# A change to a kernel

A Trainium2 kernel in raw Bass for eight cores. Each change is traced through the code before it is run; then its result is given, and at the end why.

## The inputs

From the reference program:

~~~python
kernel_name = 'mk_adj_resnorm_d2_adj_256_128d64'
~~~

The reference program's inputs, by name, type and shape, before any split over the cores:

~~~text
x: float32 [8, 2048, 256]
adj: int32 [2048, 2048]
L0_gnn_Wq: float32 [256, 256]
L0_gnn_bq: float32 [256]
L0_gnn_Wk: float32 [256, 256]
L0_gnn_bk: float32 [256]
L0_gnn_Wv: float32 [256, 256]
L0_gnn_bv: float32 [256]
L0_gnn_Wo: float32 [256, 256]
L0_gnn_bo: float32 [256]
L0_gnn_gamma: float32 [256]
L0_gnn_beta: float32 [256]
L1_gnn_W: float32 [256, 256]
L1_gnn_a: float32 [4, 128]
~~~

## The kernel

This version passes the check below. Parts that the changes do not touch are left out, as marked.

~~~python
from contextlib import ExitStack
import concourse.bass as bass
from concourse import mybir
ALU = mybir.AluOpType
ACT = mybir.ActivationFunctionType
AX = mybir.AxisListType
F32 = mybir.dt.float32
F16 = mybir.dt.float16
BF16 = mybir.dt.bfloat16
I32 = mybir.dt.int32
CORES = 8
P = 128
N, F = 2048, 256
H, D = 4, 64
CHUNK = 256
NC = N // CHUNK
NT = N // P
GROUP = 512
NG = N // GROUP
GT = GROUP // P
FT = F // P
DV = D + 1
DX = 2 * DV
HALF = N // 2
HT = HALF // P
CLIP = 80.0
EPS = 1e-5
SHIFT0 = 5.84
SHIFT1 = 8.3177661667
STEP = float(2 ** 30)
UNITS = NG * NC * H
PER_G = NC * H
STEPS = NG * NC
CTX_LAG, DEN_LAG, ADD_LAG = 4, 4, 5
PROBS, LOWS = 5, 4
LOW_EVERY = 8
SLOTS = 3
PIECES = 2 * H
PT = NT // 2
DMA = 16
def unit(k):
    return k // PER_G, k % PER_G // H, k % H
def adds_until(k):
    g, c, h = unit(k)
    return g * (PER_G - H) + ((c - 1) * H + h + 1 if c else 0)
def low_by_vector(k):
    return k % LOW_EVERY == LOW_EVERY - 1 or k == UNITS - 1
def lows(k):
    by_vector = sum(low_by_vector(i) for i in range(k + 1))
    return by_vector, k + 1 - by_vector
def piece(p, jt):
    if p < EARLY and jt < PT:
        return p
    h = PASSES[p][0]
    return W_PIECES.index((h, jt // PT, h))
def wide(p, jt):
    if p < H:
        return jt % 2 == 0 or p < EARLY and jt < PT
    return p >= LAST - 1 or jt % 2 == 0 or jt in (5, 11)
def narrow_before(m):
    return sum(not wide(p, jt) for p, jt in SEQ[:m])
def side_jobs():
    jobs = [(("V", 0, 0), 0, 1), (("V", 0, 1), 1, 1)]
# ... lines 64 to 67 left out
    for g in range(1, NG):
# ... lines 69 to 79 left out
        jobs += [(job, PER_G * g + u, n) for job, u, n in sorted(at, key=lambda a: a[1])]
    return jobs
FIRST_JOBS = [("Q", 0, 0), ("K", 0, 0), ("Q", 0, 1), ("K", 0, 1)]
SIDE_JOBS = side_jobs()
DRAIN_JOBS = [("T2", NG - 2, 0), ("T2", NG - 2, 1)]
NORM_JOBS = [("T1", NG - 1, 0), ("T1", NG - 1, 1), ("Wo", NG - 1, 0), ("Wo", NG - 1, 1)]
FILL_JOBS = [("AB", NG - 2, 0), ("Wh", NG - 2, 0), ("Wh", NG - 2, 1), ("AT", NG - 2, 0)]
LAST_JOBS = [("T2", NG - 1, 0), ("T2", NG - 1, 1), ("AB", NG - 1, 0), ("max", 0, 0), ("max", 1, 0),
             ("Wh", NG - 1, 0), ("Wh", NG - 1, 1), ("AT", NG - 1, 0)]
ORDER = FIRST_JOBS + [job for job, _, _ in SIDE_JOBS] + DRAIN_JOBS + NORM_JOBS + FILL_JOBS + LAST_JOBS
JOB = {job: i for i, job in enumerate(ORDER)}
PIECE_AT = {u + i: (job, i, n) for job, u, n in SIDE_JOBS for i in range(n)}
ENDED_AT = {u + n - 1: job for job, u, n in SIDE_JOBS}
SIDE = 6
PASSES = ([(0, 0, HT), (1, 0, HT), (0, HT, HT), (1, HT, HT), (2, 0, HT), (3, 0, HT), (2, HT, HT)] +
          [(H - 1, t, GT) for t in range(HT, NT, GT)])
LAST = len(PASSES) - 1
LOADS = LAST
EARLY = 2
SEQ = ([(p, jt) for p in range(EARLY) for jt in range(PT)] + [(p, jt) for p in range(EARLY) for jt in range(PT, NT)] +
       [(p, jt) for p in range(EARLY, len(PASSES)) for jt in range(NT)])
M_AT = {tile: m for m, tile in enumerate(SEQ)}
SCALE_AT = {M_AT[p, NT - 1] + 4: p for p in range(LAST)}
W_PIECES = [(0, 0, 2), (1, 0, 3), (0, 1, 0), (1, 1, 1), (0, 0, 0), (1, 0, 1), (2, 0, 2), (2, 1, 2), (3, 0, 3), (3, 1, 3)]
BY_VECTOR = (2, 3)
W_HIGH_AT = {19 + 8 * i: 4 + i for i in range(len(W_PIECES) - 4)}
ELU_AT = {(4, 5): 0, (4, 9): 1, (4, 13): 2, (5, 6): 3, (5, 12): 4, (6, 6): 5, (7, 9): 6, (8, 9): 7}
PROJECTED = ("Q", "K", "V")
PROJECTIONS = [job for job in ORDER if job[0] in PROJECTED]
QK = [job for job in PROJECTIONS if job[0] != "V"]
TURNS = [job for job in ORDER if job[0] in ("T1", "T2")]
def build(nc, xT, x, adjT, WqT, WkT, WvT, WoT, bq, bk, bv, bo, gamma, beta, W1, a1, out):
    with ExitStack() as ctx:
        def sb(name, shape, dt):
            return ctx.enter_context(nc.sbuf_tensor(name, shape, dt))
        def sem(name):
            return ctx.enter_context(nc.semaphore(name))
        edge = sb("edge", [P, NT, N], BF16)
        clip_hi = sb("clip_hi", [P, 2, 2, GROUP], BF16)
        adj_in = sb("adj_in", [P, 2, 2, GROUP], I32)
        xt_wh = sb("xt_wh", [P, NT * H * DV], F32)
        xk = sb("xk", [P, 2, GT, F], F32)
        w_t = sb("w_t", [P, 4, FT, F], F32)
# ... lines 123 to 158 left out
        gat_rden = sb("gat_rden", [P, HT], F32)
        sizes = {"q16": 4096, "k16": 4096, "v_hi": NC * H * DV, "v_lo": NC * H * D, "probs": PROBS * 1024, "low": LOWS * 512,
                 "parts": 1024, "ctx": 2048}
        sizes1 = {"w_hi": H * NT * DX // 2, "w_lo": H * NT * DX // 2, "steps": 2 * HALF, "g": 2 * HALF, "n": 2 * HALF,
# ... lines 163 to 168 left out
                place[name] = room[:, at:at + size]
                at += size
        q16 = place["q16"].bitcast(F16).rearrange("p (s k h n) -> p s k h n", s=2, k=2, h=H)
        k16 = place["k16"].bitcast(F16).rearrange("p (c h n) -> p c h n", c=NC, h=H)
        v_hi = place["v_hi"].bitcast(BF16).rearrange("p (c h t d) -> p c h t d", c=NC, h=H, t=2)
        v_lo = place["v_lo"].bitcast(F16).rearrange("p (c h t d) -> p c h t d", c=NC, h=H, t=2)
        probs = place["probs"].rearrange("p (u j n) -> p u j n", u=PROBS, j=2)
        probs_hi = place["probs"].bitcast(BF16).rearrange("p (u j n w) -> p u j n w", u=PROBS, j=2, w=2)[:, :, :, :, 1]
        probs_lo = place["low"].bitcast(F16).rearrange("p (u j n) -> p u j n", u=LOWS, j=2)
        parts = place["parts"].bitcast(F16).rearrange("p (s k n) -> p s k n", s=2, k=2)
        ctx0 = place["ctx"].rearrange("p (s t f) -> p s t f", s=2, t=GT)
        a_all = ctx0[:, 1, 0:2, :].rearrange("p t f -> p (t f)").rearrange("p (h s d) -> p h s d", h=H, s=2)
        wa_prod = ctx0[:, 1, 2:4, :].rearrange("p t (h d) -> p t h d", h=H)
        bv_all = ctx0[:, 1, 0, :].rearrange("p (f n) -> p f n", f=FT)
        x_t = xt_wh[:, 0:NG * FT * GROUP].rearrange("p (g f n) -> p g f n", g=NG, f=FT)
        turned = w_t[:, 1:3, :, :].rearrange("p w t f -> p (w t f)").rearrange("p (f n) -> p f n", f=FT)
        wh = xt_wh[:, :].rearrange("p (t h d) -> p t h d", t=NT, h=H)
        x1_all = xt_wh[:, 0:NT * F].rearrange("p (t f) -> p t f", f=F)
        w_hi = place["w_hi"].bitcast(BF16).rearrange("p (h t d) -> p h t d", h=H, t=NT)
        w_lo = place["w_lo"].bitcast(F16).rearrange("p (h t d) -> p h t d", h=H, t=NT)
        step_bufs = place["steps"].bitcast(BF16).rearrange("p (u n) -> p u n", u=4)
        g_bufs = place["g"].bitcast(BF16).rearrange("p (u n) -> p u n", u=4)
        n_bufs = place["n"].bitcast(BF16).rearrange("p (u n) -> p u n", u=4)
        ctx1 = place["ctx1"].rearrange("p (t f) -> p t f", f=F)
        prod_b = place["prod_b"]
        prod_a = xk[:, :, :, :].rearrange("p s t f -> p (s t f)")[:, 0:PT * DX]
        prod_0 = xt_wh[:, GT * (NG - 2) * H * DV:GT * (NG - 1) * H * DV].rearrange("p (t d) -> p t d", d=DX)
        prods = [b.rearrange("p (t d) -> p t d", d=DX) for b in (prod_a, prod_b)]
        elu_e = w_t[:, :, :, :].rearrange("p w t f -> p (w t f)").rearrange("p (u t d) -> p u t d", u=4, t=HT)
        gat_s = clip_hi[:, :, :, :].rearrange("p s j n -> p (s j n)").bitcast(F32)[:, 0:HT * DV].rearrange(
            "p (t d) -> p t d", d=DV)
        a_bc = adj_in[:, :, :, :].bitcast(F32).rearrange("p s j n -> p s (j n)")
        ps = ctx.enter_context(nc.psum_tensor("ps", [P, 8, 512], F32))
        a_dram = nc.dram_tensor("a_scratch", (NG, H, GROUP), F32, kind="Internal").ap()
        x1_dram = nc.dram_tensor("x1_scratch", (N, F), F32, kind="Internal").ap()
        s_wq = sem("wq_loaded")
        s_wk = sem("wk_loaded")
        s_b = sem("qkv_biases_loaded")
        s_wv = sem("wv_loaded")
        s_wl = sem("other_weights_loaded")
        s_xt = [sem(f"xt_loaded{g}") for g in range(NG)]
        s_xk = [sem(f"x_loaded{i}") for i in range(2)]
        s_adj = [sem(f"adj_loaded{i}") for i in range(2)]
        s_setup = sem("pool_setup")
        s_const = sem("consts_set")
        s_edge = sem("edge_made")
        s_ch = sem("clip_hi_made")
        s_s0 = sem("scores_filled")
        s_cl = sem("scores_clipped")
        s_e0 = sem("probs_made")
        s_lo_v = sem("probs_low_by_vector")
        s_lo_p = sem("probs_low_by_pool")
        s_o0 = sem("ctx_filled")
        s_rd = sem("rden_made")
        s_sc = sem("ctx_scaled")
        s_add = sem("ctx_added")
        s_fill = sem("side_filled")
        s_rs = sem("resid_made")
        s_hi = sem("projection_high_made")
        s_qkl = sem("qk_low_made")
        s_vl = sem("v_low_made")
        s_kst = [sem(f"k_stacked{p}") for p in range(FT)]
        s_qst = [sem(f"q_stacked{p}") for p in range(FT)]
        s_bv = sem("bv_on_all_columns")
        s_bias = sem("biases_made")
        s_diff = sem("beta_less_biases")
        s_wa = sem("wa_made")
        s_tt = sem("turned_copied")
        s_xb = sem("biases_added")
        s_beta = sem("beta_added")
        s_mv = sem("means_and_variances")
        s_nst = sem("norm_factor_steps")
        s_lnf = sem("first_norm_factors")
        s_ln1 = sem("first_norm_applied")
        s_gam = sem("gamma_applied")
        s_z = sem("residual_added")
        s_ln2 = sem("second_norm_factors")
        s_x1 = sem("x1_made")
        s_x1s = sem("x1_stored")
# ... lines 248 to 277 left out
        def bank_of(job):
            return SIDE + JOB[job] % 2
        def copies_until(kind, g):
            return TURNS.index((kind, g, 1)) + 1
        def x1_t(g):
            if g == NG - 1:
                return turned
            return xt_wh[:, (2048, 3072, 3120)[g]:][:, 0:FT * GROUP].rearrange("p (f n) -> p f n", f=FT)
        def used(job):
            kind, g, i = job
            if kind in ("Q", "K"):
                return s_qkl, QK.index(job) + 1
            return {"V": (s_vl, 2 * g + i + 1), "bias": (s_bias, 1),
                    "T1": (s_tt, TURNS.index(job) + 1 if job in TURNS else 0),
                    "T2": (s_tt, TURNS.index(job) + 1 if job in TURNS else 0),
                    "Wo": (s_rs, 2 * g + i + 1), "Wh": (s_whc, 2 * g + i + 1),
                    "AB": (s_ab, g + 1), "AT": (s_ar, g + 1), "max": (s_gv, 2 * g + 2),
                    "early max": (s_ge, 2 * g + 2)}[kind]
        def prod(r):
            return prod_0 if r < EARLY else prods[r % 2]
        def piece_tiles(r):
            h, kh, place_h = W_PIECES[r]
            return slice(PT * kh, PT * kh + PT), h, place_h
        block = ctx.enter_context(nc.Block())
        @block.sync
        def _(sp):
            def load_adj(s):
                g, c = divmod(s, NC)
                if s >= 2:
                    sp.wait_ge(s_edge, s - 1)
                src = adjT[c * CHUNK:(c + 1) * CHUNK, g * GROUP:(g + 1) * GROUP].rearrange("(j p) n -> p j n", p=P)
                sp.dma_start(adj_in[:, s % 2, :, :], src).then_inc(s_adj[s % 2], DMA)
            def load_xt(g):
                src = xT[:, g * GROUP:(g + 1) * GROUP].rearrange("(f p) n -> p f n", p=P)
                sp.dma_start(x_t[:, g, :, :], src).then_inc(s_xt[g], DMA)
            def load_x(g):
                if g >= 2:
                    sp.wait_ge(s_x1s, DMA * (g - 1))
                    sp.wait_ge(s_fill, JOB["T2", g - 2, 1] + 1)
                src = x[g * GROUP:(g + 1) * GROUP, :].rearrange("(t p) f -> p t f", p=P)
                sp.dma_start(xk[:, g % 2, :, :], src).then_inc(s_xk[g % 2], DMA)
            def stack_k(tg, p):
                sp.wait_ge(s_qkl, QK.index(("K", tg, p)) + 1)
                for e in range(2):
                    for k in range(2):
                        sp.dma_start(k16[D * k:D * k + D, 2 * tg:2 * tg + 2, 2 * p + e, :],
                                     parts[D * e:D * e + D, 1, k, :].rearrange("p (c n) -> p c n", c=2)
                                     ).then_inc(s_kst[p], DMA)
            def stack_q(g, p):
                sp.wait_ge(s_qkl, QK.index(("Q", g, p)) + 1)
                if g >= 2:
                    sp.wait_ge(s_s0, PER_G * (g - 1))
                for e in range(2):
                    for k in range(2):
                        sp.dma_start(q16[D * k:D * k + D, g % 2, :, 2 * p + e, :],
                                     parts[D * e:D * e + D, 0, :, :]).then_inc(s_qst[p], DMA)
            def store_a(g):
                sp.wait_ge(s_ar, g + 1)
                sp.dma_start(a_dram[g].rearrange("h (t n) -> (h t) n", t=GT), a_rows[:, :]).then_inc(s_as, DMA)
            def store_x1(g):
                sp.wait_ge(s_x1, g + 1)
                dst = x1_dram[g * GROUP:(g + 1) * GROUP, :].rearrange("(t p) f -> p t f", p=P)
                sp.dma_start(dst, xk[:, g % 2, :, :]).then_inc(s_x1s, DMA)
            sp.dma_start(w_t[:, 0, :, :], WqT.rearrange("(t p) f -> p t f", p=P)).then_inc(s_wq, DMA)
# ... lines 342 to 348 left out
            def load_later(s):
                if s in (0, 1):
                    load_xt(2 + s)
                if s == 2:
                    sp.dma_start(w_t[:, 3, :, :], WoT.rearrange("(t p) f -> p t f", p=P)).then_inc(s_wl, DMA)
                    sp.dma_start(w1[:, :, :], W1.rearrange("(t p) f -> p t f", p=P)).then_inc(s_wl, DMA)
                    sp.dma_start(a_all, a1.rearrange("h (s d) -> h s d", s=2).partition_broadcast(P)).then_inc(s_wl, DMA)
                if s == 3:
                    for t, v in ((gamma_all, gamma), (beta_all, beta), (bias_all, bo)):
                        sp.dma_start(t[:, :], v.partition_broadcast(P)).then_inc(s_wl, DMA)
                if s in (4, 6):
                    load_x(s // 2 - 2)
            for s in range(STEPS):
                g, c = divmod(s, NC)
                if s + 2 < STEPS:
                    load_adj(s + 2)
                if g == 0 and c // 2 + 1 < NG:
# ... lines 366 to 378 left out
            def load_a(i):
                h, t0, _ = PASSES[i]
                half = t0 // HT
                if i >= 2:
                    sp.wait_ge(s_st, M_AT[i - 2, NT - 1] + 1)
                src = a_dram[2 * half:2 * half + 2, h, :].partition_broadcast(P)
                sp.dma_start(a_bc[:, i % 2, :].rearrange("p (g n) -> p g n", g=2), src).then_inc(s_abc[i % 2], DMA)
            store_x1(NG - 2)
            sp.wait_ge(s_edge, STEPS)
            sp.wait_ge(s_as, DMA * 2)
            for i in range(EARLY):
                load_a(i)
            store_a(NG - 2)
            store_x1(NG - 1)
            store_a(NG - 1)
            sp.wait_ge(s_as, DMA * NG)
            for i in range(EARLY, LOADS):
                load_a(i)
                if i == 4:
                    sp.wait_ge(s_x1s, DMA * NG)
                    sp.wait_ge(s_pr, 2 * len(W_PIECES))
                    sp.dma_start(x1_all, x1_dram.rearrange("(t p) f -> p t f", p=P)).then_inc(s_x1l, DMA)
            o = out.rearrange("(t p) f -> p t f", p=P)
            for i in range(NG - 1):
                sp.wait_ge(s_res, i + 1)
                sp.dma_start(o[:, GT * i:GT * i + GT, :], x1_all[:, GT * i:GT * i + GT, :]).then_inc(s_out, DMA)
            for i, done in ((0, (s_resv, 1)), (2, (s_res, NG))):
                sp.wait_ge(*done)
                two = slice(GT * (NG - 1) + i, GT * (NG - 1) + i + 2)
                sp.dma_start(o[:, two, :], x1_all[:, two, :]).then_inc(s_out, DMA)
            sp.wait_ge(s_out, DMA * (NG + 1))
        @block.gpsimd
        def _(pool):
            nc.gpsimd.memset(consts[:, 0:1], SHIFT0).then_inc(s_setup, 1)
            nc.gpsimd.memset(consts[:, 1:2], SHIFT1).then_inc(s_setup, 1)
            nc.gpsimd.memset(consts[:, 2:3], -CLIP).then_inc(s_setup, 1)
            nc.gpsimd.memset(v_hi[:, :, :, :, D:DV].rearrange("p c h t d -> p (c h t) d"), 1.0).then_inc(s_setup, 1)
            nc.gpsimd.memset(ident[:, :], 0.0).then_inc(s_setup, 1)
            nc.gpsimd.memset(ones[:, :], 1.0).then_inc(s_setup, 1)
            pool.wait_ge(s_setup, 6)
            nc.gpsimd.memset(neg_half[:, :], -0.5).then_inc(s_nst, 1)
            nc.gpsimd.affine_select(out=ident[:, :], in_=ident[:, :], compare_op=ALU.not_equal, fill=1.0,
                                    base=0, pattern=[[-1, P]], channel_multiplier=1).then_inc(s_const, 1)
            def low0(k):
                pool.wait_ge(s_e0, k + 1)
                if k >= LOWS:
                    pool.wait_ge(s_o0, k - LOWS + 1)
                nc.gpsimd.tensor_tensor(probs_lo[:, k % LOWS, :, :], probs[:, k % PROBS, :, :], probs_hi[:, k % PROBS, :, :],
                                        ALU.subtract).then_inc(s_lo_p, 1)
            def add_to_x(g, row, i):
                two = slice(2 * i, 2 * i + 2)
                return nc.gpsimd.tensor_tensor(xk[:, g % 2, two, :], xk[:, g % 2, two, :],
                                               row[:, :].unsqueeze(1).to_broadcast([P, 2, F]), ALU.add)
            def add_biases(g, i):
                if g == 0:
                    pool.wait_ge(s_bias, 1)
                pool.wait_ge(s_xk[g % 2], DMA * (g // 2 + 1))
                add_to_x(g, bias_all, i).then_inc(s_xb, 1)
            def add_beta(g, i):
                if g == 0:
                    pool.wait_ge(s_diff, 1)
                pool.wait_ge(s_rs, 2 * g + i + 1)
                add_to_x(g, beta_all, i).then_inc(s_beta, 1)
            def norm_out(g, part, i):
                z = ctx0[:, g % 2, 2 * i:2 * i + 2, :]
                if part == 0:
                    pool.wait_ge(s_ln1, 2 * g + i + 1)
                    nc.gpsimd.tensor_tensor(z, z, gamma_all[:, :].unsqueeze(1).to_broadcast([P, 2, F]),
                                            ALU.mult).then_inc(s_gam, 1)
                else:
                    pool.wait_ge(s_gam, 2 * g + i + 1)
                    pool.wait_ge(s_beta, 2 * g + i + 1)
                    nc.gpsimd.tensor_tensor(z, z, xk[:, g % 2, 2 * i:2 * i + 2, :], ALU.add).then_inc(s_z, 1)
            norms = 0
            def norm_factors(n, ready, at=0):
                nonlocal norms
                norms += 1
                of = slice(at, at + n)
                pool.wait_ge(s_mv, norms)
                nc.gpsimd.tensor_scalar(var[:, of], mv[:, of, 1], EPS, 1.0, ALU.add, ALU.mult).then_inc(s_nst, 1)
                nc.gpsimd.tensor_scalar(neg_mean[:, of], mv[:, of, 0], -1.0, 1.0, ALU.mult, ALU.mult).then_inc(s_nst, 1)
                pool.wait_ge(s_nst, 3 * norms)
                nc.gpsimd.tensor_tensor(rstd[:, of], var[:, of], neg_half[:, of], ALU.pow).then_inc(s_nst, 1)
                pool.wait_ge(s_nst, 3 * norms + 1)
                nc.gpsimd.tensor_tensor(shift[:, of], neg_mean[:, of], rstd[:, of], ALU.mult).then_inc(ready, 1)
            def ones_of_wh(g):
                pool.wait_ge(s_fill, JOB["Wh", g, 0] + 1)
                nc.gpsimd.memset(wh[:, GT * g:GT * g + GT, :, D:DV].rearrange("p t h d -> p (t h) d"),
                                 1.0).then_inc(s_wh1, 1)
            for k in range(UNITS):
# ... lines 469 to 473 left out
                if g >= 1 and u in (15, 27):
                    if u == 15 and g >= 2:
                        pool.wait_ge(s_x1, g - 1)
                    norm_factors(GT, s_lnf if u == 15 else s_ln2)
                if g >= 1 and u in (13, 16):
# ... lines 479 to 485 left out
            def products(r):
                tiles, h, _ = piece_tiles(r)
                if r == 0:
                    pool.wait_ge(s_wh1, NG // 2)
                    pool.wait_ge(s_whc, NG)
                    pool.wait_ge(s_fill, JOB["Wh", NG - 3, 1] + 1)
                    pool.wait_ge(s_xy0, 2)
                    pool.wait_ge(s_y0, 1)
                elif r == 1:
                    pool.wait_ge(s_wlo, 1)
                else:
                    pool.wait_ge(s_wlo, max(r - 1, BY_VECTOR[-1] + 1))
                for i, f in enumerate((gat_x0, gat_y0) if r < EARLY else (gat_x, gat_y)):
                    nc.gpsimd.tensor_tensor(prod(r)[:, :, i * DV:(i + 1) * DV], wh[:, tiles, h, :],
                                            f[:, h, tiles].unsqueeze(2).to_broadcast([P, PT, DV]),
                                            ALU.mult).then_inc(s_pr, 1)
            def products_low(r):
                tiles, _, place_h = piece_tiles(r)
                pool.wait_ge(s_wh, r + 1)
                nc.gpsimd.tensor_tensor(w_lo[:, place_h, tiles, :], prod(r), w_hi[:, place_h, tiles, :],
                                        ALU.subtract).then_inc(s_wlo, 1)
            pool.wait_ge(s_xy0, 2)
            nc.gpsimd.tensor_scalar(gat_y0[:, :, :], gat_y0[:, :, :], -1.0, 0.0, ALU.mult, ALU.add).then_inc(s_y0, 1)
            for r in range(len(W_PIECES)):
# ... lines 510 to 514 left out
                if r == 0:
                    for i in range(2):
                        add_beta(NG - 1, i)
                    pool.wait_ge(s_x1, NG - 1)
                    norm_factors(GT, s_lnf)
                if r == 1:
                    pool.wait_ge(s_wlo, EARLY)
                    ones_of_wh(NG - 2)
                    ones_of_wh(NG - 1)
            pool.wait_ge(s_x1l, DMA)
            nc.gpsimd.tensor_scalar(x1_all, x1_all, 1.0, -1.0, ALU.mult, ALU.add).then_inc(s_x1m, 1)
            norm_factors(HT, s_ln3)
            pool.wait_ge(s_res, 1)
            norm_factors(GT, s_ln3)
            pool.wait_ge(s_res, 2)
            norm_factors(GT, s_ln3, at=GT)
        @block.tensor
        def _(pe):
            def fill(job):
                if JOB[job] >= 2:
                    pe.wait_ge(*used(ORDER[JOB[job] - 2]))
                return ps[:, bank_of(job), :]
            def project(job, i, n):
                kind, g, p = job
                o = fill(job) if i == 0 else ps[:, bank_of(job), :]
                quarters = range(4 * i // n, 4 * (i + 1) // n)
                for q in quarters:
                    f, half = q % 2, q // 2
                    if kind in "QK":
                        cols = slice(half * GROUP // 2, (half + 1) * GROUP // 2)
                        last = nc.tensor.matmul(o[:, cols], w_t[:, "QK".index(kind), f, p * P:p * P + P],
                                                x_t[:, g, f, cols], start=(f == 0), stop=(f == FT - 1))
# ... lines 547 to 552 left out
            def bias(job):
                o = fill(job)
                pe.wait_ge(s_wl, DMA * 6)
                pe.wait_ge(s_bv, 1)
                for f in range(FT):
                    last = nc.tensor.matmul(o[:, 0:F], bv_all[:, f, :], w_t[:, 3, f, :],
                                            start=(f == 0), stop=(f == FT - 1))
                last.then_inc(s_fill, 1)
            def turn(job):
                kind, g, f = job
                o = fill(job)
                if f == 0 and kind == "T1":
                    pe.wait_ge(s_const, 1)
                    pe.wait_ge(s_add, adds_until(PER_G * (g + 1) - 1))
                elif f == 0:
                    pe.wait_ge(s_x1, g + 1)
                src = (ctx0 if kind == "T1" else xk)[:, g % 2, :, :]
                for t in range(GT):
                    last = nc.tensor.transpose(o[:, t * P:t * P + P], src[:, t, f * P:f * P + P], ident[:, :])
                last.then_inc(s_fill, 1)
            def by_tokens(job, i, n):
                kind, g, two = job
                o = fill(job) if i == 0 else ps[:, bank_of(job), :]
                pe.wait_ge(s_tt, copies_until("T1" if kind == "Wo" else "T2", g))
                src = turned if kind == "Wo" else x1_t(g)
# ... lines 578 to 585 left out
            def node_scores(job, i, n):
                g = job[1]
                o = fill(job) if i == 0 else ps[:, bank_of(job), :]
                pe.wait_ge(s_tt, copies_until("T2", g))
                pe.wait_ge(s_wa, 1)
                for t in range(GT * i // n, GT * (i + 1) // n):
                    for f in range(FT):
                        last = nc.tensor.matmul(o[:, t * 2 * H:(t + 1) * 2 * H], x1_t(g)[:, f, t * P:t * P + P],
                                                wa[:, f, :, :], start=(f == 0), stop=(f == FT - 1))
                if i == n - 1:
                    last.then_inc(s_fill, 1)
            def rows_of_a(job):
                o = fill(job)
                pe.wait_ge(s_ab, job[1] + 1)
                nc.tensor.transpose(o[0:H * GT, 0:P], a_group[:, :], ident[:, :]).then_inc(s_fill, 1)
            def maximum(job):
                o = fill(job)
                ready = s_gv if job[0] == "max" else s_ge
                if job[1] == 0:
                    pe.wait_ge(ready, 1)
                    nc.tensor.transpose(o[0:H, 0:P], gat_max[:, :], ident[:, :]).then_inc(s_fill, 1)
                else:
                    pe.wait_ge(ready, 3)
                    nc.tensor.matmul(o[:, 0:H], ones[0:H, :], gat_diag[:, :], start=True,
                                     stop=True).then_inc(s_fill, 1)
            def side(job, i=0, n=1):
                kind = job[0]
                if kind in ("Wo", "Wh"):
                    by_tokens(job, i, n)
                elif kind in PROJECTED:
                    project(job, i, n)
                elif kind == "AB":
                    node_scores(job, i, n)
                else:
                    {"bias": bias, "T1": turn, "T2": turn, "AT": rows_of_a,
                     "max": maximum, "early max": maximum}[kind](job)
            def scores0(k):
# ... lines 623 to 627 left out
                if k >= 2:
                    pe.wait_ge(s_cl, k - 1)
                for j in range(2):
                    for part in range(2):
                        last = nc.tensor.matmul(ps[:, 2 * (k % 2) + j, :], k16[:, c, h, j * P:j * P + P],
                                                q16[:, g % 2, part, h, :], start=(part == 0), stop=(part == 1))
                last.then_inc(s_s0, 1)
# ... lines 635 to 726 left out
        def _(act):
            def filled(job):
                act.wait_ge(s_fill, JOB[job] + 1)
                return ps[:, bank_of(job), :]
            def high(job):
                kind, g, i = job
# ... lines 733 to 743 left out
            def copy_turned(job):
                o = filled(job)
                dst = turned if job[0] == "T1" else x1_t(job[1])
                nc.scalar.activation(dst[:, job[2], :], o, ACT.Copy).then_inc(s_tt, 1)
            def copy_wh(job):
                kind, g, i = job
                o = filled(job)
                nc.scalar.activation(wh[:, GT * g + 2 * i:GT * g + 2 * i + 2, :, 0:D],
                                     o.rearrange("p (t h d) -> p t h d", t=2, h=H), ACT.Copy).then_inc(s_whc, 1)
            def copy_a(job):
                o = filled(job)
                if job[1] >= 1:
                    act.wait_ge(s_as, DMA * job[1])
                nc.scalar.activation(a_rows[:, :], o[0:H * GT, 0:P], ACT.Copy).then_inc(s_ar, 1)
            def side(job):
                use = {"Q": high, "K": high, "V": high, "T1": copy_turned, "T2": copy_turned, "Wh": copy_wh,
                       "AT": copy_a}.get(job[0])
                if use:
                    use(job)
            def exp0(k):
                act.wait_ge(s_cl, k + 1)
                nc.scalar.activation(probs[:, k % PROBS, :, :], probs[:, k % PROBS, :, :], ACT.Exp, scale=0.125,
                                     bias=consts[:, 0:1]).then_inc(s_e0, 1)
            def apply_norm(g, second, t):
                act.wait_ge(s_ln2 if second else s_lnf, g + 1)
                z = ctx0[:, g % 2, t, :]
                return nc.scalar.activation(xk[:, g % 2, t, :] if second else z, z, ACT.Identity,
                                            scale=rstd[:, t:t + 1], bias=shift[:, t:t + 1])
            def post(g, u):
                if u in (19, 20):
                    i = u - 19
                    apply_norm(g, False, 2 * i)
                    apply_norm(g, False, 2 * i + 1).then_inc(s_ln1, 1)
                if u in (31, 32):
                    i = u - 31
                    apply_norm(g, True, 2 * i)
                    last = apply_norm(g, True, 2 * i + 1)
                    if i == 1:
                        last.then_inc(s_x1, 1)
            def scale0(k):
# ... lines 784 to 790 left out
                for t in range(GT):
                    o = ps[:, 4 + k % 2, t * DV:t * DV + D]
                    last = nc.scalar.activation(o if c else ctx0[:, g % 2, t, h * D:h * D + D], o, ACT.Copy,
                                                scale=rden[:, k % 4, t:t + 1])
                last.then_inc(s_sc, 1)
            act.dma_start(w_t[:, 1, :, :], WkT.rearrange("(t p) f -> p t f", p=P)).then_inc(s_wk, DMA)
            for k, v in enumerate((bq, bk, bv)):
                act.dma_start(b_qkv[:, k, :], v).then_inc(s_b, DMA)
            act.dma_start(x_t[:, 1, :, :], xT[:, GROUP:2 * GROUP].rearrange("(f p) n -> p f n", p=P)).then_inc(s_xt[1], DMA)
            act.wait_ge(s_setup, 6)
            act.wait_ge(s_b, 3 * DMA)
# ... lines 802 to 824 left out
            def w_high(r):
                tiles, _, place_h = piece_tiles(r)
                act.wait_ge(s_pr, 2 * r + 2)
                if r >= EARLY and place_h >= H - EARLY:
                    act.wait_ge(s_o1, EARLY * PT)
                nc.scalar.activation(w_hi[:, place_h, tiles, :], prod(r), ACT.Copy).then_inc(s_wh, 1)
            def step(m):
                p, jt = SEQ[m]
                h, t0, n = PASSES[p]
                i = min(p, LOADS - 1)
                if jt == 0:
                    act.wait_ge(s_abc[i % 2], DMA * (i // 2 + 1))
                if m >= 4:
                    act.wait_ge(s_g, m - 3)
                at = t0 % HT * P
                nc.scalar.activation(step_bufs[:, m % 4, 0:n * P], a_bc[:, i % 2, at:at + n * P], ACT.Relu, scale=STEP,
                                     bias=b_step[:, h, jt:jt + 1]).then_inc(s_st, 1)
            def elu_exp(p):
                h, t0, n = PASSES[p]
                act.wait_ge(s_c1, p + 1)
                if p >= 4:
                    act.wait_ge(s_elu, p - 3)
                nc.scalar.activation(elu_e[:, p % 4, 0:n, :], ctx1[:, t0:t0 + n, h * D:h * D + D],
                                     ACT.Exp).then_inc(s_ee, 1)
            def result(t):
                act.wait_ge(s_ln3, max(t // GT, 1))
                done = nc.scalar.activation(x1_all[:, t, :], ctx1[:, t, :], ACT.Identity,
                                            scale=rstd[:, t % HT:t % HT + 1], bias=shift[:, t % HT:t % HT + 1])
                if t % GT == GT - 1:
                    done.then_inc(s_res, 1)
            def fit(p):
                h = PASSES[p][0]
                act.wait_ge(s_o1, (p + 1) * PT)
                act.wait_ge(s_xy, 5)
                for k0, k1, ns in ((0, 2, SLOTS), (2, 3, HT - 2 * SLOTS)):
                    o = ps[:, 3 * p + k0:3 * p + k1, 0:ns * DX].rearrange("p k (s d) -> p k s d", d=DX)
                    for i in range(2):
                        part = o[:, :, :, i * DV:(i + 1) * DV]
                        last = nc.scalar.activation(part, part, ACT.Copy, scale=gat_fit[:, i, h:h + 1])
                last.then_inc(s_fit, 1)
# ... lines 865 to 893 left out
            fit(0)
            step(15)
            w_high(3)
            for m in range(16, len(SEQ)):
                p, jt = SEQ[m]
                step(m)
                if m == 21:
                    side(("AT", NG - 1, 0))
                if m == 18:
                    fit(1)
                if m in W_HIGH_AT:
                    w_high(W_HIGH_AT[m])
                if (p, jt - 1) in ELU_AT:
                    elu_exp(ELU_AT[p, jt - 1])
                if p == LAST - 1 and jt >= NT - GT:
                    result(jt - NT + GT)
            for t in range(GT, 3 * GT):
                result(t)
            elu_exp(LAST)
            for t in range(NT - 2, NT):
                result(t)
        @block.vector
        def _(dve):
            steps = 0
            def did(instruction):
                nonlocal steps
                steps += 1
                return instruction.then_inc(s_dve, 1)
            def settled(but=0):
                dve.wait_ge(s_dve, steps - but)
            def filled(job):
                dve.wait_ge(s_fill, JOB[job] + 1)
                return ps[:, bank_of(job), :]
            def in_turns(a):
                return a.rearrange("p j n -> p n j")
            def make_edge(s):
                g, c = divmod(s, NC)
                dve.wait_ge(s_adj[s % 2], DMA * (s // 2 + 1))
                nc.vector.tensor_scalar(in_turns(edge[:, 2 * c:2 * c + 2, g * GROUP:(g + 1) * GROUP]),
                                        in_turns(adj_in[:, s % 2, :, :]), 0.0, 1.0, ALU.is_equal, ALU.subtract).then_inc(s_edge, 1)
            def low(job):
                kind, g, i = job
                dve.wait_ge(s_hi, PROJECTIONS.index(job) + 1)
                o = ps[:, bank_of(job), :]
                if kind == "V":
                    nc.vector.tensor_tensor(v_lo[:, 2 * g + i, :, :, :], o.rearrange("p (t h d) -> p h t d", t=2, h=H),
                                            v_hi[:, 2 * g + i, :, :, 0:D], ALU.subtract).then_inc(s_vl, 1)
                else:
                    s = "QK".index(kind)
                    nc.vector.scalar_tensor_tensor(out=parts[:, s, 1, :], in0=o, scalar=b_qkv[:, s, i:i + 1],
                                                   in1=parts[:, s, 0, :], op0=ALU.add,
                                                   op1=ALU.subtract).then_inc(s_qkl, 1)
            def finish_bias(job):
                o = filled(job)
                nc.vector.scalar_tensor_tensor(out=bias_all[:, :], in0=o[:, 0:F], scalar=float(NC),
                                               in1=bias_all[:, :], op0=ALU.mult, op1=ALU.add).then_inc(s_bias, 1)
                dve.wait_ge(s_bias, 1)
                nc.vector.tensor_tensor(beta_all[:, :], beta_all[:, :], bias_all[:, :],
                                        ALU.subtract).then_inc(s_diff, 1)
            def make_clip(s):
                g, c = divmod(s, NC)
                dve.wait_ge(s_edge, s + 1)
                nc.vector.tensor_scalar(clip_hi[:, s % 2, :, :], edge[:, 2 * c:2 * c + 2, g * GROUP:(g + 1) * GROUP],
                                        -2 * CLIP, -CLIP, ALU.mult, ALU.add).then_inc(s_ch, 1)
            def make_wa(part):
                s = part // 2
                if part == 0:
                    dve.wait_ge(s_wl, DMA * 6)
                settled()
                for f in range(FT):
                    if part % 2 == 0:
                        last = nc.vector.tensor_tensor(wa_prod[:, f, :, :],
                                                       w1[:, f, :].rearrange("p (h d) -> p h d", h=H),
                                                       a_all[:, :, s, :], ALU.mult)
                    else:
                        last = nc.vector.tensor_reduce(wa[:, f, s, :], wa_prod[:, f, :, :], AX.X, ALU.add)
                if part < 3:
                    did(last)
                else:
                    last.then_inc(s_wa, 1)
                    nc.vector.tensor_copy(bv_all, b_qkv[:, 2, :].unsqueeze(2).to_broadcast([P, FT, P])).then_inc(s_bv, 1)
            def resid(job):
                kind, g, i = job
                o = filled(job)
                dve.wait_ge(s_xb, 2 * g + i + 1)
                two = slice(2 * i, 2 * i + 2)
                nc.vector.tensor_tensor(ctx0[:, g % 2, two, :], o.rearrange("p (t f) -> p t f", t=2),
                                        xk[:, g % 2, two, :], ALU.add).then_inc(s_rs, 1)
            def statistics(src, tiles, at=0):
                for i, t in enumerate(tiles):
                    did(nc.vector.bn_stats(stats[:, at + i, :], src[:, t, :]))
            def spread(n, at=0):
                settled()
                for t in range(at, at + n):
                    last = nc.vector.bn_aggr(mv[:, t, :], stats[:, t, :])
                last.then_inc(s_mv, 1)
            def copy_ab(job):
                g = job[1]
                o = filled(job)
                if g >= 1:
                    dve.wait_ge(s_fill, JOB["AT", g - 1, 0] + 1)
                by_part = o[:, 0:GT * 2 * H].rearrange("p (t s h) -> p s h t", s=2, h=H)
                for s in range(2):
                    nc.vector.tensor_copy(ab[:, s, :, GT * g:GT * g + GT], by_part[:, s, :, :])
                nc.vector.tensor_copy(a_group[:, :].rearrange("p (h t) -> p h t", h=H),
                                      by_part[:, 0, :, :]).then_inc(s_ab, 1)
            def greatest(part, kind, ready, tiles):
                if part == 0:
                    dve.wait_ge(s_ab, tiles.stop // GT)
                    nc.vector.tensor_reduce(gat_max[:, :], ab[:, 1, :, tiles], AX.X, ALU.max).then_inc(ready, 1)
                else:
                    o = filled((kind, 0, 0))
                    nc.vector.tensor_reduce(gat_max4[:, :], o[0:H, 0:P], AX.X, ALU.max).then_inc(ready, 1)
                    dve.wait_ge(ready, 2)
                    nc.vector.tensor_scalar(gat_diag[:, :], ident[0:H, 0:H], gat_max4[:, 0:1], None,
                                            ALU.mult).then_inc(ready, 1)
# ... lines 1010 to 1027 left out
            def post_last():
# ... lines 1029 to 1040 left out
                for t in range(GT):
                    did(nc.vector.scalar_tensor_tensor(out=z[:, t, :], in0=z[:, t, :], scalar=mv[:, t, 0:1],
                                                       in1=gamma_all[:, :], op0=ALU.subtract, op1=ALU.mult))
                copy_ab(("AB", NG - 2, 0))
                settled()
# ... lines 1046 to 1057 left out
                for t in range(GT):
                    last = nc.vector.tensor_scalar(xk[:, g % 2, t, :], z[:, t, :], mv[:, t, 0:1],
                                                   rstd[:, t:t + 1], ALU.subtract, ALU.mult)
                last.then_inc(s_x1, 1)
            def beside0(k, j):
                g, u = divmod(k, PER_G)
                if g >= 1:
                    post(g - 1, u, j)
                if g >= 2:
                    post(g - 2, PER_G + u, j)
            def clip0(k):
                g, c, h = unit(k)
                dve.wait_ge(s_s0, k + 1)
                if h == 0:
                    dve.wait_ge(s_ch, g * NC + c + 1)
                if k >= PROBS:
                    dve.wait_ge(s_o0, k - PROBS + 1)
                nc.vector.scalar_tensor_tensor(out=probs[:, k % PROBS, :, :], in0=ps[:, 2 * (k % 2):2 * (k % 2) + 2, :],
                                               scalar=-CLIP, in1=clip_hi[:, (g * NC + c) % 2, :, :],
                                               op0=ALU.max, op1=ALU.min).then_inc(s_cl, 1)
            def low0(k):
                dve.wait_ge(s_e0, k + 1)
                if k >= LOWS:
                    dve.wait_ge(s_o0, k - LOWS + 1)
                nc.vector.tensor_tensor(probs_lo[:, k % LOWS, :, :], probs[:, k % PROBS, :, :], probs_hi[:, k % PROBS, :, :],
                                        ALU.subtract).then_inc(s_lo_v, 1)
            def invert0(k):
                dve.wait_ge(s_o0, k + 1)
                if k >= 4:
                    dve.wait_ge(s_sc, k - 3)
                nc.vector.reciprocal(rden[:, k % 4, :], ps[:, 4 + k % 2, D:GT * DV:DV]).then_inc(s_rd, 1)
            def add0(k):
                g, c, h = unit(k)
                dve.wait_ge(s_sc, k + 1)
                if c >= 2:
                    dve.wait_ge(s_add, adds_until(k - H))
                acc = ctx0[:, g % 2, :, h * D:h * D + D]
                o = ps[:, 4 + k % 2, 0:GT * DV].rearrange("p (t d) -> p t d", d=DV)[:, :, 0:D]
                nc.vector.tensor_tensor(acc, o, acc, ALU.add).then_inc(s_add, 1)
            def products(r):
                tiles, h, _ = piece_tiles(r)
                dve.wait_ge(s_wlo, EARLY)
                dve.wait_ge(s_wh1, NG)
                dve.wait_ge(s_whc, 2 * NG)
                dve.wait_ge(s_x1s, DMA * NG)
                dve.wait_ge(s_fill, JOB["T2", NG - 1, 1] + 1)
                for i, f in enumerate((gat_x, gat_y)):
                    nc.vector.tensor_tensor(prod(r)[:, :, i * DV:(i + 1) * DV], wh[:, tiles, h, :],
                                            f[:, h, tiles].unsqueeze(2).to_broadcast([P, PT, DV]),
                                            ALU.mult).then_inc(s_pr, 1)
            def products_low(r):
                tiles, _, place_h = piece_tiles(r)
                dve.wait_ge(s_wh, r + 1)
                nc.vector.tensor_tensor(w_lo[:, place_h, tiles, :], prod(r), w_hi[:, place_h, tiles, :],
                                        ALU.subtract).then_inc(s_wlo, 1)
            def mask1(m):
                p, jt = SEQ[m]
                _, t0, n = PASSES[p]
                made = narrow_before(m)
                there = edge[:, jt, t0 * P:(t0 + n) * P]
                dve.wait_ge(s_st, m + 1)
                if m >= 4:
# ... lines 1120 to 1126 left out
            def scale1(p):
                h, first, n = PASSES[p]
                o = ps[:, 3 * (p % 2):3 * (p % 2) + 3, 0:SLOTS * DX].rearrange("p k (s d) -> p k s d", d=DX)
                full = n // SLOTS
                pieces = ((0, full, SLOTS), (full, full + 1, n - full * SLOTS))
                dve.wait_ge(s_o1, M_AT[p, NT - 1] + 1)
                settled()
                for k0, k1, ns in pieces:
# ... lines 1135 to 1137 left out
                    did(nc.vector.tensor_tensor(gat_s[:, t0:t1, :].rearrange("p (k s) d -> p k s d", s=ns),
                                                o[:, k0:k1, 0:ns, DV:DX],
                                                cb.unsqueeze(3).to_broadcast([P, k1 - k0, ns, DV]), ALU.mult))
                settled()
                for k0, k1, ns in pieces:
                    t0 = k0 * SLOTS
                    gs = gat_s[:, t0:t0 + (k1 - k0) * ns, :].rearrange("p (k s) d -> p k s d", s=ns)
                    did(nc.vector.tensor_tensor(gs, o[:, k0:k1, 0:ns, 0:DV], gs, ALU.add))
                settled()
                did(nc.vector.tensor_scalar(gat_den[:, 0:n], gat_s[:, 0:n, D], 1e-37, None, ALU.max))
# ... lines 1148 to 1150 left out
                nc.vector.tensor_tensor(ctx1[:, first:first + n, h * D:h * D + D], gat_s[:, 0:n, 0:D],
                                        gat_rden[:, 0:n].unsqueeze(2).to_broadcast([P, n, D]),
                                        ALU.mult).then_inc(s_c1, 1)
            def elu(p):
                h, t0, n = PASSES[p]
                tiles, cols = slice(t0, t0 + n), slice(h * D, h * D + D)
                e, o = elu_e[:, p % 4, 0:n, :], ctx1[:, tiles, cols]
                if p == 0:
                    dve.wait_ge(s_x1m, 1)
                dve.wait_ge(s_ee, p + 1)
                did(nc.vector.scalar_tensor_tensor(out=e, in0=e, scalar=1.0, in1=x1_all[:, tiles, cols],
                                                   op0=ALU.min, op1=ALU.add))
                settled()
                nc.vector.scalar_tensor_tensor(out=o, in0=o, scalar=0.0, in1=e,
                                               op0=ALU.max, op1=ALU.add).then_inc(s_elu, 1)
            def beside1(m):
                p, jt = SEQ[m]
                if m in SCALE_AT:
                    scale1(SCALE_AT[m])
                if (p, jt) in ELU_AT:
                    elu(ELU_AT[p, jt])
                if (p, jt) in ((LAST - 2, 11), (LAST - 2, 13)):
                    i = jt // 2 - 5
                    dve.wait_ge(s_elu, 6)
                    statistics(ctx1, range(GT * i, GT * i + GT), GT * i)
                if (p, jt) == (LAST - 1, 0):
                    spread(HT)
                if (p, jt) == (LAST, 11):
                    dve.wait_ge(s_elu, LAST)
                    statistics(ctx1, range(2 * GT, 3 * GT))
                if (p, jt) == (LAST, 12):
                    dve.wait_ge(s_ln3, 1)
                    spread(GT)
            make_edge(0)
            make_clip(0)
            dve.wait_ge(s_b, 3 * DMA)
            for job in FIRST_JOBS:
                low(job)
            for k in range(UNITS):
                s = k // H + 1
                beside0(k, 0)
                clip0(k)
                beside0(k, 1)
                if k and low_by_vector(k - 1):
                    low0(k - 1)
                if k >= ADD_LAG and unit(k - ADD_LAG)[1]:
                    add0(k - ADD_LAG)
                if k >= DEN_LAG:
                    invert0(k - DEN_LAG)
                beside0(k, 2)
                if k % H == 1 and s < STEPS:
                    make_edge(s)
                if k % H == 2 and s < STEPS:
                    make_clip(s)
                if ENDED_AT.get(k - 1) in PROJECTIONS:
                    low(ENDED_AT[k - 1])
                if 19 <= k < 23:
                    make_wa(k - 19)
                if k == 27:
                    finish_bias(("bias", 0, 0))
            for k in range(UNITS, UNITS + ADD_LAG):
                add0(k - ADD_LAG)
                if k - DEN_LAG < UNITS:
                    invert0(k - DEN_LAG)
                if k == UNITS:
                    low0(UNITS - 1)
                if k == UNITS + 1:
                    o = filled(("early max", 1, 0))
                    nc.vector.tensor_copy(gat_b0[:, :], o[:, 0:H]).then_inc(s_ge, 1)
                    dve.wait_ge(s_ge, 4)
                    nc.vector.tensor_tensor(gat_nd0[:, :, :], gat_b0[:, :].unsqueeze(2).to_broadcast([P, H, PT]),
                                            ab[:, 1, :, 0:PT], ALU.subtract).then_inc(s_ge, 1)
            early = GT * (NG - 2)
            dve.wait_ge(s_ab, NG - 2)
            nc.vector.tensor_scalar(b_step[:, :, 0:early], ab[:, 1, :, 0:early], STEP, None,
                                    ALU.mult).then_inc(s_bst, 1)
            for f in range(FT):
                o = filled(("T1", NG - 1, f))
                dve.wait_ge(s_tt, TURNS.index(("T1", NG - 1, f)))
                nc.vector.tensor_copy(turned[:, f, :], o).then_inc(s_tt, 1)
            post_last()
            for m in range(6, 10):
                mask1(m)
            copy_ab(("AB", NG - 1, 0))
            greatest(0, "max", s_gv, slice(0, NT))
            nc.vector.tensor_scalar(b_step[:, :, early:], ab[:, 1, :, early:], STEP, None,
# ... lines 1237 to 1242 left out
            dve.wait_ge(s_gv, 4)
            top = gat_b[:, :].unsqueeze(2).to_broadcast([P, H, NT])
            nc.vector.tensor_tensor(gat_nd[:, :, :], top, ab[:, 1, :, :], ALU.subtract).then_inc(s_gv, 1)
            nc.vector.tensor_tensor(gat_c[:, :, :], top, ab[:, 0, :, :], ALU.add).then_inc(s_gv, 1)
            nc.vector.tensor_tensor(gat_less[:, :], gat_b0[:, :], gat_b[:, :], ALU.subtract).then_inc(s_gv, 1)
            dve.wait_ge(s_xy, 3)
            did(nc.vector.tensor_scalar(gat_y[:, :, :], gat_y[:, :, :], -1.0, None, ALU.mult))
# ... lines 1250 to 1270 left out
def kernel(x, adj, L0_gnn_Wq, L0_gnn_bq, L0_gnn_Wk, L0_gnn_bk, L0_gnn_Wv, L0_gnn_bv, L0_gnn_Wo, L0_gnn_bo,
# ... lines 1272 to 1275 left out
    def by_partition(v):
        return _np.ascontiguousarray(_np.asarray(v).reshape(FT, P).T)
    def across(w):
        return _np.ascontiguousarray(_np.asarray(w).T)
    x = _np.asarray(x)
    shared = {"adjT": across(adj), "WqT": across(L0_gnn_Wq), "WkT": across(L0_gnn_Wk), "WvT": across(L0_gnn_Wv),
# ... lines 1282 to 1287 left out
    args = [nc.dram_tensor(n, maps[0][n].shape, mybir.dt.from_np(maps[0][n].dtype), kind="ExternalInput").ap()
            for n in names]
    args.append(nc.dram_tensor("out", (N, F), F32, kind="ExternalOutput").ap())
    build(nc, *args)
    r = _run(nc, maps, core_ids=list(range(CORES)))
    return _np.stack([r.results[i]["out"] for i in range(CORES)], axis=0)
~~~

## The check

Each version is built for the chip and then run in the instruction-level simulator with its race detector on. The run must end, and the outputs must be finite and agree with the reference within bounds. A version can fail by a data race, a semaphore race, a deadlock, NaN or inf, wrong values, a read of memory that it has not written, or a refusal by the build. The simulator fills memory that was never written with NaN and refuses most reads of bytes that still belong to an earlier tile. The race detector takes semaphore waits and drains, with what follows from them, as order. Queue order serves between TensorE's matmuls and transposes, except in the row-tile case below; on another engine it does not order a compute instruction's write after an earlier compute instruction's read, whatever the distance. It also counts as data races, when nothing orders them, two engines on one PSUM bank and 32-partition quadrant, reads included; two matmuls from different row tiles of one tiling mode into one bank and quadrant; and two Pool instructions in which different Q7 cores both read or both write the same 16 partitions, the cores being counted from each operand's start partition. A wait on an engine's compute instruction covers its earlier compute instructions. Most reads of SBUF or PSUM bytes last written under another tensor's name are refused, padding included.

## Change 1, to the kernel above

~~~diff
--- before.py
+++ after.py
@@ -199,6 +199,7 @@
             "p (t d) -> p t d", d=DV)
         a_bc = adj_in[:, :, :, :].bitcast(F32).rearrange("p s j n -> p s (j n)")
         ps = ctx.enter_context(nc.psum_tensor("ps", [P, 8, 512], F32))
+        one = ps[:, 4, GT * DV:GT * DV + 2]
         a_dram = nc.dram_tensor("a_scratch", (NG, H, GROUP), F32, kind="Internal").ap()
         x1_dram = nc.dram_tensor("x1_scratch", (N, F), F32, kind="Internal").ap()
         s_wq = sem("wq_loaded")
@@ -211,6 +212,7 @@
         s_adj = [sem(f"adj_loaded{i}") for i in range(2)]
         s_setup = sem("pool_setup")
         s_const = sem("consts_set")
+        s_one = sem("one_set")
         s_edge = sem("edge_made")
         s_ch = sem("clip_hi_made")
         s_s0 = sem("scores_filled")
@@ -924,13 +926,13 @@
             def filled(job):
                 dve.wait_ge(s_fill, JOB[job] + 1)
                 return ps[:, bank_of(job), :]
-            def in_turns(a):
-                return a.rearrange("p j n -> p n j")
             def make_edge(s):
                 g, c = divmod(s, NC)
                 dve.wait_ge(s_adj[s % 2], DMA * (s // 2 + 1))
-                nc.vector.tensor_scalar(in_turns(edge[:, 2 * c:2 * c + 2, g * GROUP:(g + 1) * GROUP]),
-                                        in_turns(adj_in[:, s % 2, :, :]), 0.0, 1.0, ALU.is_equal, ALU.subtract).then_inc(s_edge, 1)
+                nc.vector.scalar_tensor_tensor(out=edge[:, 2 * c:2 * c + 2, g * GROUP:(g + 1) * GROUP],
+                                               in0=adj_in[:, s % 2, :, :], scalar=0.0,
+                                               in1=one[:, :].unsqueeze(2).to_broadcast([P, 2, GROUP]),
+                                               op0=ALU.is_equal, op1=ALU.subtract).then_inc(s_edge, 1)
             def low(job):
                 kind, g, i = job
                 dve.wait_ge(s_hi, PROJECTIONS.index(job) + 1)
@@ -1181,6 +1183,8 @@
                 if (p, jt) == (LAST, 12):
                     dve.wait_ge(s_ln3, 1)
                     spread(GT)
+            nc.vector.memset(one, 1.0).then_inc(s_one, 1)
+            dve.wait_ge(s_one, 1)
             make_edge(0)
             make_clip(0)
             dve.wait_ge(s_b, 3 * DMA)
~~~

### Trace

1. The hunks in order:
 - `one = ps[:, 4, GT * DV:GT * DV + 2]` names PSUM bank 4, fp32 columns 260 and 261.
 - `s_one` is a new semaphore.
 - `make_edge` drops `in_turns` and becomes `scalar_tensor_tensor`, with `adj_in` as in0 and `one` broadcast to [128, 2, 512] as in1. It still increments `s_edge`.
 - A VectorE memset of `one` to 1.0 increments `s_one`, and VectorE waits for 1 before `make_edge(0)`.

2. Is the arithmetic unchanged? The old form is (adj == 0) - 1.0 over a swapped j/n view. The new form is (adj == 0) - one. An adj of 0 gives 0, and any other gives -1. Source and destination are both [P, 2, 512] in matching order, so the values agree.

3. Are the operands legal? `one[:, :]` is [128, 2], `unsqueeze(2)` gives [128, 2, 1], and the broadcast gives [128, 2, 512]. in0 is int32 in SBUF, in1 is fp32 in PSUM, and the output is bf16 in SBUF. The Trainium skill's PSUM page allows VectorE one tensor input from PSUM, and there is exactly one. The memset writes a 4-byte dtype at column 260, byte 1040, inside the 2 KiB bank. Legal.

4. Do the bytes of `one` survive? They are written once, under the name `ps`, before any read, with `s_one` >= 1 between. Unit results are read at columns 0 to 259 of banks 4 and 5 (`0:GT * DV`, `D:GT * DV:DV`). A starting matmul in bank 4 clears has_written bits over the bank but leaves data alone, as the PSUM page says. The fit and scale1 phase over banks 0 to 5 comes after the last `make_edge(31)`. Side jobs use `SIDE + JOB % 2`, banks 6 and 7. The value holds; the columns are disjoint from other users.

5. Disjoint columns do not settle bank sharing: the check counts two engines in one bank and quadrant, reads included. Users of bank 4 are the units with even k: context writes by TensorE, `invert0` and `add0` on VectorE, and `scale0` on ScalarE through `ps[:, 4 + k % 2, ...]`. Every `make_edge(s)` now reads bank 4 on all four quadrants.

6. First trips. `make_edge(0)` runs before the unit loop, with TensorE in banks 6/7 for projections and 0 to 3 for scores. `make_edge(1)` runs at k = 1. With CTX_LAG = 4, context 0 follows scores 4, which waits `s_cl` >= 3, that is `clip0(2)`. That VectorE instruction is later than `make_edge(1)`, so this pair is ordered.

7. Next trip, k = 5, `make_edge(2)`. VectorE has passed `clip0(5)` (`s_s0` >= 6, `s_o0` >= 1) and `invert0(1)` (`s_o0` >= 2). Unit 2 uses bank 4, and nothing on VectorE has waited for `s_o0` >= 3; `invert0(2)` comes at k = 6. In the other direction, scores 6 waits `s_cl` >= 5, which is `clip0(4)`, earlier than `make_edge(2)`. Context 2 goes with lag 4 behind scores 6. Its own waits are left out, but its inputs are probs 2 and low 2 (`low_by_vector(2)` is false), made without `make_edge(2)`. Does `s_edge` reach TensorE some other way? It feeds `load_adj` and `make_clip(2)`, which serves `clip0(8)` onward; neither gates context 2. TensorE may write bank 4 while VectorE reads it.

8. The ScalarE side at the same trip: `scale0(0)` has c = 0, reads bank 4 and writes `ctx0`. It needs `rden` from `invert0(0)`, done at k = 4. VectorE's first wait on `s_sc` is in `invert0(4)` at k = 8 (`s_sc` >= 1), since `add0` is skipped while c is 0. So `make_edge(2)` has no wait on `scale0(0)`. The front lines of `scale0` and its issuing loop are left out, so its exact place is not asserted.

9. A middle trip, k = 61, `make_edge(16)`: VectorE has `s_o0` >= 58 from `invert0(57)`, and `add0(57)` took `s_sc` >= 58. Unit 58 uses bank 4. Scores 62 waits `s_cl` >= 61, `clip0(60)`, again before this `make_edge`. The last, k = 121, `make_edge(31)`, repeats this with unit 118 in bank 4. The overlap recurs each step.

10. The removed form touched only SBUF, so it needed no wait for this bank, and step 7 finds none that covers unit 2's context write. Legality, values and the first write are sound. The unordered bank 4 read in `make_edge(2)` against the context write of unit 2, with `scale0(0)` beside it, comes first. The forecast is a PSUM bank conflict reported as a data race, long before outputs are compared.

Verdict before the run: it fails with a data race (chance of passing: 4 in 100).

### Result

The version failed with a data race.

~~~text
PsumBankConflict: PSUM bank conflict (core 0): DVE READ(ps) and the earlier PE WRITE(ps) both use PSUM bank 4, partitions 0-31, and nothing orders them: the earlier instruction is PE instruction #137 and engine DVE is only synchronized with PE instructions through #120.
Prior Instruction I-986 :  PE Matmult out=[dt.float32@ps_set+2178:[[4096, 128], [1, 65]]] in=[dt.bfloat16@room_set+16644:[[45120, 128], [1, 65]], dt.float16@room_set+37184:[[45120, 128], [1, 128]]] start_tensor_calc=False stop_tensor_calc=False tile_size=(128, 128) tile_position=(0, 0) 
Current Instruction I-12104 : DVE TensorScalarPtr wait:S[adj_loaded0]>=32 out=[dt.bfloat16@edge_set+8192:[[32768, 128], [2048, 2], [1, 512]]] in=[dt.int32@adj_in_set:[[2048, 128], [1, 1024]], 0, dt.float32@ps_set+2308:[[4096, 128], [1, 2], [0, 512]]] op0=AluOpType.is_equal reverse0=False op1=AluOpType.subtract reverse1=False apply_transpose=False is_tensor_scalar_addr=False is_scalar_tensor_tensor=True is_tensor_tensor_scan=False negate_second_output=False  update:S[edge_made]++1
~~~

## Trying a fix

Step 7 found this fault: the read of `dt.float32@ps_set+2308` is `one` in `make_edge(2)`, and PE #137 is unit 2's context matmul, beyond #120. A repair needs a bank only VectorE uses: bank 5, after `s_o0` covers unit k - 4 and before `invert0` releases it.

~~~diff
--- before.py
+++ after.py
@@ -200,5 +200,5 @@
         a_bc = adj_in[:, :, :, :].bitcast(F32).rearrange("p s j n -> p s (j n)")
         ps = ctx.enter_context(nc.psum_tensor("ps", [P, 8, 512], F32))
-        one = ps[:, 4, GT * DV:GT * DV + 2]
+        one = ps[:, 5, GT * DV:GT * DV + 2]
         a_dram = nc.dram_tensor("a_scratch", (NG, H, GROUP), F32, kind="Internal").ap()
         x1_dram = nc.dram_tensor("x1_scratch", (N, F), F32, kind="Internal").ap()
@@ -1200,9 +1200,11 @@
                 if k >= ADD_LAG and unit(k - ADD_LAG)[1]:
                     add0(k - ADD_LAG)
+                if k % H == 1 and s < STEPS:
+                    if k >= DEN_LAG:
+                        dve.wait_ge(s_o0, k - DEN_LAG + 1)
+                    make_edge(s)
                 if k >= DEN_LAG:
                     invert0(k - DEN_LAG)
                 beside0(k, 2)
-                if k % H == 1 and s < STEPS:
-                    make_edge(s)
                 if k % H == 2 and s < STEPS:
                     make_clip(s)
~~~

At k = 5, 9 and so on, unit k - 4 is odd and uses bank 5. Its matmuls have ended, `scale0` still needs `s_rd` from the following `invert0`, and the next context write in bank 5 likely waits for that chain. Columns 260 and 261 stay untouched. Risks are a left-out early use of bank 5, and a deadlock if a left-out sync wait ahead of `load_adj` needs the delayed `invert0`. Both look unlikely, so a pass is expected. Chance of passing: 87 in 100.

The patched version passed the check.

The pass confirms that `make_edge` may read bank 5 between the `s_o0` wait and `invert0(k - 4)`; the patched version was not run on a chip. It cures the fault and keeps the PSUM operand. The try's "needs a bank only VectorE uses" is too strong: other engines use bank 5 too, and the patch reads it only at a point where they are ordered on both sides; a constant in SBUF would also have removed the bank access. From k = 5 on, `invert0(k - 4)`, and `scale0(k - 4)` behind it, now follow `make_edge` in those trips. That `scale0` needs `s_rd`, and what the next context write waits for, rested on left-out lines.

## Why change 1 failed

The rule that decides is by bank and quadrant: two engines, reads included, need an order even at disjoint columns. It comes from the check and the PSUM page. Before the change `make_edge` had all its operands in SBUF, so it needed no such order. A chip would be harmed when the two accesses overlap: the page measures `PSUM_COLLISION` and wrong data for the reader, at disjoint columns too. Not run on a chip.

The trace in hindsight. The forecast was right, by the right cause. Step 7 decided it: `s_o0` stands at 2 and scores 6 waits only for `clip0(4)`; both recount correctly.

Step 9 is false in one number: "`add0(57)` took `s_sc` >= 58". `ADD_LAG` is 5, so at k = 61 the call is `add0(56)`, which waits for `s_sc` >= 57. The bank argument there is unaffected.

Steps 6 and 7 placed the context matmuls by `CTX_LAG` with their issuing lines left out; the message settles the pair in step 7. Step 8's ScalarE conflict, `scale0(0)` against `make_edge(2)`, also rested partly on left-out lines. The message does not report it. In the patched version those two use different banks, 4 and 5.

To carry over. When a change parks a constant in unused columns of a PSUM bank, check each new access against every other engine's accesses to that bank and quadrant. For each pair, find an order one way or the other: count the semaphore value the new access has actually waited for, or find the wait that holds the other engine until the new access is done.
